# A change to a kernel

A Trainium2 kernel in Tile for eight cores. Each change is traced through the code before it is run; then its result is given, and at the end why.

## The reference

~~~python
import numpy as np
import jax
import jax.numpy as jnp
def _softmax(x, axis=-1):
    return jax.nn.softmax(x, axis=axis)
def _gelu(x):
    return jax.nn.gelu(x, approximate=True)
def _silu(x):
    return jax.nn.silu(x)
def _sigmoid(x):
    return jax.nn.sigmoid(x)
def _layernorm(x, axis=-1, eps=1e-05):
    m = jnp.mean(x, axis=axis, keepdims=True)
    v = jnp.var(x, axis=axis, keepdims=True)
    return (x - m) / jnp.sqrt(v + eps)
def _scatter_add(tgt, idx, src, axis=0):
    return tgt.at[idx].add(src)
def _segment_sum(src, seg, n):
    return jax.ops.segment_sum(src, seg, n)
kernel_name = 'mk_rec_standalone_d1_rec_r8_23d28b'
def setup_float32(seed: int=0):
    np.random.seed(seed)
    _w = jnp.asarray
    def _rec_inputs():
        import jax
        import jax.numpy as jnp
        _rk = jax.random.key(0)
        r_inputs = -0.000611745 + 1.00059 * jax.random.normal(jax.random.fold_in(_rk, 1), (2048, 39, 16), jnp.float32)
        return r_inputs
    r_inputs = _rec_inputs()
    def _L0_rec_setup():
        import jax, jax.numpy as jnp
        import numpy as np
        B, M, K = (512, 39, 16)
        CIN_LAYERS = [128, 128, 128]
        key = jax.random.key(0)
        ks = jax.random.split(key, 8)
        inputs = jax.random.normal(ks[0], (B, M, K), jnp.float32)
        params = {}
        h = M
        for i, f in enumerate(CIN_LAYERS):
            params[f'W{i}'] = jax.random.normal(ks[1 + 2 * i], (h * M, f), jnp.float32) * 0.05
            params[f'b{i}'] = jnp.zeros((f,), jnp.float32)
            h = f // 2
        out_size = sum((f // 2 for f in CIN_LAYERS))
        params['W_lin'] = jax.random.normal(ks[7], (out_size, 1), jnp.float32) * 0.05
        return {'inputs': inputs, **params}
    _L0_rec_all = _L0_rec_setup()
    _L0_rec_in = {k: v for k, v in _L0_rec_all.items() if k in ('W0', 'b0', 'W1', 'b1', 'W2', 'b2', 'W_lin')}
    del _L0_rec_all
    return {'r_inputs': r_inputs, 'L0_rec_W0': _L0_rec_in['W0'], 'L0_rec_b0': _L0_rec_in['b0'], 'L0_rec_W1': _L0_rec_in['W1'], 'L0_rec_b1': _L0_rec_in['b1'], 'L0_rec_W2': _L0_rec_in['W2'], 'L0_rec_b2': _L0_rec_in['b2'], 'L0_rec_W_lin': _L0_rec_in['W_lin']}
def reference_float32(r_inputs, L0_rec_W0, L0_rec_b0, L0_rec_W1, L0_rec_b1, L0_rec_W2, L0_rec_b2, L0_rec_W_lin):
    import jax
    import jax.numpy as jnp
    def _L0_rec_ref(inputs, W0, b0, W1, b1, W2, b2, W_lin):
        import jax, jax.numpy as jnp
        import numpy as np
        B, M, K = (512, 39, 16)
        CIN_LAYERS = [128, 128, 128]
        Ws = [W0, W1, W2]
        bs = [b0, b1, b2]
        x0 = inputs
        prev = inputs
        results = []
        for i, f in enumerate(CIN_LAYERS):
            h = prev.shape[1]
            Wr = Ws[i].reshape(h, M, f)
            z = jax.nn.relu(jnp.einsum('bhk,bmk,hmf->bfk', prev, x0, Wr) + bs[i][None, :, None])
            half = f // 2
            results.append(z[:, :half])
            prev = z[:, half:]
        pooled = jnp.sum(jnp.concatenate(results, axis=1), axis=-1)
        return pooled @ W_lin
    y = _L0_rec_ref(r_inputs, L0_rec_W0, L0_rec_b0, L0_rec_W1, L0_rec_b1, L0_rec_W2, L0_rec_b2, L0_rec_W_lin)
    return y
_drawn_inputs = setup_float32
def setup_float32(seed=0):
    import zlib
    import numpy as np
    out = dict(_drawn_inputs(seed))
    spreads = {'L0_rec_b0': (0.0, 0.1), 'L0_rec_b1': (0.0, 0.1), 'L0_rec_b2': (0.0, 0.458)}
    factors = {}
    for name, (base, spread) in spreads.items():
        noise = np.random.default_rng([zlib.crc32(name.encode()), seed]).standard_normal(out[name].shape)
        drawn = base * np.exp(spread * noise) if base else spread * noise
        out[name] = jnp.asarray(drawn.astype(out[name].dtype))
    for name, factor in factors.items():
        out[name] = (out[name] * factor).astype(out[name].dtype)
    return out
def setup_inputs():
    return {k: jnp.asarray(v).astype(jnp.bfloat16) for k, v in setup_float32(0).items()}
def reference(**inputs):
    out = reference_float32(**{k: v.astype(jnp.float32) for k, v in inputs.items()})
    return jax.tree.map(lambda v: v.astype(jnp.bfloat16), out)
~~~

## The kernel

This version passes the check below.

~~~python
import ml_dtypes
import numpy as np
import concourse.bass as bass
from concourse import mybir
BF = mybir.dt.bfloat16
F32 = mybir.dt.float32
AF = mybir.ActivationFunctionType
ALU = mybir.AluOpType
ET = mybir.EngineType
NC = 8
N = 512
T = 19
R6 = 12
G = 10
def input_shard_spec():
    return {"r_inputs": (("core_a", "core_b", "hbm"), None, None)}
def _blocks():
    rows = [(0, a, divmod(40 * a, 39)) for a in range(39)]
    for d in range(1, 21):
        rows += [(d, a, divmod(40 * a + d, 39)) for a in range(38 if d < 20 else 19)]
    assert len({tuple(sorted(p)) for _, _, p in rows}) == 780 == len(rows)
    return rows
POS = (6, 0, 1, 2, 3, 4, 5)
def _constants():
    rows = _blocks()
    sums = np.zeros((128, 7, 128), np.float32)
    fold = np.zeros((128, 7, 39), np.float32)
    incid = sorted({(POS[r // 128], d) for r, (d, _, _) in enumerate(rows)})
    place = np.full((76, len(incid)), -1000.0, np.float32)
    spans = []
    for i, (pos, e) in enumerate(incid):
        t = POS.index(pos)
        for r, (d, a, (h, m)) in enumerate(rows):
            if e != d:
                continue
            if d == 0:
                both = [a] * (a < 38) + [37 + a] * (a > 0)
            else:
                both = [a, a + 19 if d == 20 else 38 + (a + d - 1) % 38]
            for k in both:
                place[k, i] = r - 128 * t
        ps = [r - 128 * t for r in range(len(rows)) if rows[r][0] == e and 0 <= r - 128 * t < 128]
        spans.append((min(ps), max(ps) + 1))
    for r, (d, a, (h, m)) in enumerate(rows):
        t, p = divmod(r, 128)
        for q in {h, m}:
            for col in (p, 64 + p) if t == 6 else (p,):
                sums[q, t, col] = sums[64 + q, t, col] = 1.0
            if h != m:
                fold[p, POS[t], q] -= 1.0
        if h == m:
            fold[p, POS[t], h] += 2.0 if h in (0, 38) else 1.0
    bf = lambda v: np.ascontiguousarray(v.reshape(v.shape[0], -1)).astype(ml_dtypes.bfloat16)
    count = np.tile(np.arange(128, dtype=np.float32), (76, 1))
    place = np.concatenate([bf(count), place.view(ml_dtypes.bfloat16)], 1)
    fold = np.pad(fold.reshape(128, -1), [(0, 0), (0, 89)])
    return incid, spans, bf(np.eye(128, dtype=np.float32)), bf(sums), bf(fold), place
def kernel(tc, ins, outs):
    nc = tc.nc
    x, out = ins["r_inputs"], outs[0]
    W0, W1, W2 = (ins[f"L0_rec_W{i}"] for i in range(3))
    b0, b1, b2 = (ins[f"L0_rec_b{i}"] for i in range(3))
    wlin = ins["L0_rec_W_lin"]
    incid, spans, ident_np, sums_np, fold_np, place_np = _constants()
    ident_d = nc.inline_tensor(ident_np, name="c_ident")
    sums_d = nc.inline_tensor(sums_np, name="c_sums")
    fold_d = nc.inline_tensor(fold_np, name="c_fold")
    place_d = nc.inline_tensor(place_np, name="c_place")
    NI = len(incid)
    xd = nc.dram_tensor("xd", [40, 4 * N], BF)
    xe = nc.dram_tensor("xe", [40 * 16, 256], BF)
    xe_c = xe[:, :].rearrange("(m k) b -> m (k b)", k=16)
    with (
        tc.tile_pool(name="const", bufs=1) as cp,
        tc.tile_pool(name="bx", bufs=3) as bp,
        tc.tile_pool(name="prod", bufs=5) as pp,
        tc.tile_pool(name="sq", bufs=2) as sp,
        tc.tile_pool(name="act", bufs=3) as ap,
        tc.tile_pool(name="pz", bufs=3, space=bass.MemoryType.PSUM) as pz,
        tc.tile_pool(name="ps", bufs=2, space=bass.MemoryType.PSUM) as ps,
        tc.tile_pool(name="py", bufs=1, space=bass.MemoryType.PSUM) as py,
        tc.manual_schedule(engines={ET.PE, ET.Activation, ET.DVE, ET.SP, ET.Pool}),
    ):
        zero = cp.tile([128, N], BF, name="zero")
        xn = cp.tile([128, 2, 1024], BF, name="xn")
        ident = cp.tile([128, 128], BF, name="ident")
        sums = cp.tile([128, 7, 128], BF, name="sums")
        fold = cp.tile([128, 7 * 39 + 89], BF, name="fold")
        sym = cp.tile([76, NI, 128], BF, name="sym")
        place = cp.tile([76, 128 + 2 * NI], BF, name="place")
        wn = cp.tile([76, 21, 128], BF, name="wn")
        w1 = cp.tile([128, T + 1, 128], BF, name="w1")
        w2 = cp.tile([128, T, 64], BF, name="w2")
        w2m = cp.tile([128, 128], BF, name="w2m")
        bias_b = cp.tile([128, 3], BF, name="bias_b")
        bias = cp.tile([128, 3], F32, name="bias")
        wl = cp.tile([128, 2, 32], BF, name="wl")
        xT = cp.tile([128, NC, N], BF, name="xT")
        junk = cp.tile([128, 1], F32, name="junk")
        ones = cp.tile([128, 1], BF, name="ones")
        def w0_rows(first, step):
            return bass.AP(tensor=W0[:, :].tensor, offset=W0[:, :].offset + first * 128,
                           ap=[[40 * 128, 38], [step * 128, 21], [1, 128]])
        xv = lambda bt: x[bt * 128:(bt + 1) * 128].rearrange("b m k -> b (m k)")
        flat = lambda v: v.rearrange("p t f -> p (t f)")
        nc.sync.dma_start(out=place[:], in_=place_d[:, :])
        nc.scalar.dma_start(out=xn[:, 0, 0:624], in_=xv(0))
        nc.sync.dma_start(out=ident[:], in_=ident_d[:, :])
        nc.sync.dma_start(out=xn[:, 1, 0:624], in_=xv(1))
        nc.sync.dma_start(out=flat(sums[0:39]), in_=sums_d[0:39])
        nc.sync.dma_start(out=flat(sums[64:103]), in_=sums_d[0:39])
        nc.sync.dma_start(out=wn[0:38], in_=w0_rows(0, 1))
        nc.sync.dma_start(out=wn[38:76], in_=w0_rows(40, -1))
        nc.sync.dma_start(out=fold[:], in_=fold_d[:, :])
        nc.gpsimd.memset(sym[:, 0:12], 0.0)
        nc.vector.memset(zero[:], 0.0)
        nc.vector.memset(xn[:, :, 624:1024], 0.0)
        nc.vector.memset(wl[:], 0.0)
        nc.vector.memset(ones[:], 1.0)
        nc.vector.memset(w2m[:], 0.0)
        nc.vector.memset(sym[:, 12:NI], 0.0)
        where = place[:, 128:128 + 2 * NI].bitcast(F32)
        def place_sym(g):
            for i, (t, d) in enumerate(incid):
                if t // 4 == g:
                    lo, hi = spans[i]
                    for base in (0, 64) if t == POS[6] else (0,):
                        nc.vector.tensor_scalar(out=sym[:, i, base + lo:base + hi], in0=place[:, lo:hi],
                                                scalar1=where[:, i:i + 1], scalar2=None, op0=ALU.is_equal)
        place_sym(0)
        place_sym(1)
        nc.scalar.activation(junk[:], zero[:, 0:1], AF.Square)
        col = lambda v, a, n: v[a:a + n].unsqueeze(1)
        nc.gpsimd.dma_start(out=bias_b[:, 0:1], in_=col(b0, 0, 128))
        nc.gpsimd.dma_start(out=bias_b[:, 1:2], in_=col(b1, 0, 128))
        nc.gpsimd.dma_start(out=wl[:, 0, 0:1], in_=wlin[0:128])
        for half in range(2):
            r = slice(64 * half, 64 * half + 64)
            nc.gpsimd.dma_start(out=bias_b[r, 2:3], in_=col(b2, 0, 64))
            nc.gpsimd.dma_start(out=wl[r, 1, 0:1], in_=wlin[128:192])
        def warm_up(n):
            warm = py.tile([128, N], F32, name="warm", tag="z2")
            for i in range(n):
                nc.tensor.matmul(warm[:], zero[:, 0:128], zero[:], start=True, stop=True)
        warm_up(7)
        bx, bm = {}, {}
        def bx_tile(c):
            if c not in bx:
                bx[c] = bp.tile([128, T, N], BF, name="b")
            return bx[c]
        def load_b(c, spans=((0, 5), (5, 10), (10, 15), (15, 19))):
            b = bx_tile(c)
            for lo, hi in spans:
                for half in range(2):
                    src = (xd if c < 4 else xe_c)[half * 20 + lo:half * 20 + hi, c * N:(c + 1) * N]
                    nc.sync.dma_start(out=b[half * 64:(half + 1) * 64, lo:hi],
                                      in_=src.unsqueeze(0).to_broadcast([64, hi - lo, N]))
        def load_m(j):
            bm[j] = bp.tile([128, N], BF, name="bm", bufs=2)
            for i in range(2):
                c = 2 * j + i
                src = (xd if c < 4 else xe_c)[19:20, c * N:(c + 1) * N].to_broadcast([64, N])
                nc.sync.dma_start(out=bm[j][64 * i:64 * i + 64], in_=src)
        def spread(out, c, cols):
            for i in range(4):
                k, bt = divmod(c * 4 + i, 2)
                xk = xn[:, bt].rearrange("p (m k) -> p k m", k=16)[:, k]
                for half in range(2):
                    nc.tensor.matmul(out[half * 64:half * 64 + 64, i * 128:(i + 1) * 128], cols(xk, half), ident[:],
                                     is_transpose=True, start=True, stop=True, tile_position=(0, 64 * half))
        def make_b(c, t, n, pool, tag, eng):
            b = bx_tile(c)
            s = pool.tile([128, 2, N], BF, name="mb", tag=tag)
            for i in range(n):
                spread(s[:, i], c, lambda xk, half: xk[:, 20 * half + t + i:20 * half + t + i + 1].to_broadcast([128, 64]))
            if eng is nc.vector:
                nc.vector.tensor_copy(out=b[:, t:t + n], in_=s[:, 0:n])
            else:
                nc.scalar.activation(b[:, t:t + n], s[:, 0:n], AF.Copy)
        def transpose(c, n, pool, tag):
            pt = pool.tile([128, n, N], BF, name="pt", tag=tag)
            for i in range(n):
                spread(pt[:, i], c + i, lambda xk, half: xk)
            nc.scalar.activation(xT[:, c:c + n], pt[:], AF.Copy)
        xe_s = cp.tile([128, 5, 256], BF, name="xe_s")
        def transpose_all():
            pa = pz.tile([128, 4, 256], BF, name="pa", tag="z")
            pb = py.tile([128, 1, 256], BF, name="pb", tag="z2")
            for i in range(5):
                for bt in range(2):
                    out = (pa if i < 4 else pb)[:, i % 4, bt * 128:(bt + 1) * 128]
                    nc.tensor.matmul(out, xn[:, bt, i * 128:(i + 1) * 128], ident[:],
                                     is_transpose=True, start=True, stop=True)
            nc.scalar.activation(xe_s[:, 0:4], pa[:], AF.Copy)
            nc.scalar.activation(xe_s[:, 4:5], pb[:], AF.Copy)
        def load_xt(c, n):
            for half in range(2):
                nc.sync.dma_start(out=xT[64 * half:64 * half + 40, c:c + n].rearrange("p c n -> p (c n)"),
                                  in_=xe_c[:, c * N:(c + n) * N])
        def store_xd(c, n):
            nc.sync.dma_start(out=xd[:, c * N:(c + n) * N], in_=xT[0:40, c:c + n].rearrange("p c n -> p (c n)"))
        sq = {}
        def sums_burst(parts):
            for i0 in range(0, len(parts), 2):
                s = ps.tile([128, 2, N], F32, name="s", tag="s")
                for i, (c, t) in enumerate(parts[i0:i0 + 2]):
                    nc.tensor.matmul(s[:, i], sums[64 * i:64 * i + 39, t], xT[64 * i:64 * i + 39, c],
                                     start=True, stop=True, tile_position=(64 * i, 0))
                c, t = parts[i0]
                if c not in sq:
                    sq[c] = sp.tile([128, 6, N], BF, name="sq")
                nc.scalar.activation(sq[c][:, t:t + 2], s[:], AF.Square)
        def sums_last(j):
            s = py.tile([128, N], F32, name="sl", tag="z2")
            for i in range(2):
                nc.tensor.matmul(s[64 * i:64 * i + 64], sums[64 * i:64 * i + 39, 6, 0:64],
                                 xT[64 * i:64 * i + 39, 2 * j + i], start=True, stop=True,
                                 tile_position=(64 * i, 64 * i))
            sq["last", j] = sp.tile([128, N], BF, name="sq6")
            nc.scalar.activation(sq["last", j][:], s[:], AF.Square)
        sf = [cp.tile([128, N], F32, name=f"sf{i}") for i in range(2)]
        for v in sf:
            nc.gpsimd.memset(v[:], 0.0)
        def gather_last(pairs):
            for h, op in ((7, ALU.bypass), (27, ALU.add)):
                for j in pairs:
                    for i in range(2):
                        c = 2 * j + i
                        nc.gpsimd.dma_start(out=sf[j % 2][64 * i:64 * i + R6], accum_op=op,
                                            in_=xe_c[h:h + R6, c * N:(c + 1) * N])
        def sums_part(j, part):
            a, b = 2 * j, 2 * j + 1
            if b < NC:
                tiles = [(c, t) for c in (a, b) for t in range(6)]
                sums_burst(tiles[4 * part:4 * part + 4])
                if part == 2 and j == 1:
                    sums_last(j)
                elif part == 2:
                    sq["last", j] = sp.tile([128, N], BF, name="sq6")
                    nc.scalar.activation(sq["last", j][:], sf[j % 2][:], AF.Square)
        wh = cp.tile([128, 7, 128], BF, name="wh")
        st = {}
        def evict_prev(z, layer, fast=False):
            a = ap.tile([128, N], BF, name=f"a{layer}")
            bcol = bias[:, layer:layer + 1]
            nc.scalar.activation(a[64:128], z[64:128], AF.Relu, bias=bcol[64:128])
            if fast:
                nc.vector.tensor_copy(out=a[0:64], in_=a[64:128])
            else:
                nc.scalar.activation(a[0:64], z[64:128], AF.Relu, bias=bcol[64:128])
            return a
        def evict_out(z, layer, r01):
            nc.scalar.activation(r01[64 * layer:64 * layer + 64], z[0:64], AF.Relu, bias=bias[0:64, layer:layer + 1])
        def evict(z, layer, r01):
            a = evict_prev(z, layer)
            evict_out(z, layer, r01)
            return a
        L0 = (1, 2, 3, 4, 5, 0)
        def l0_six(c, order=L0, z=None):
            first = z is None
            if first:
                z = pz.tile([128, N], F32, name="z", tag="z")
            for n, t in enumerate(order):
                nc.tensor.matmul(z[:], wh[:, POS[t]], sq[c][:, t], start=first and n == 0, stop=False)
            return z
        def l0_last(c, z, stop=True):
            i = c % 2
            nc.tensor.matmul(z[:], wh[64 * i:64 * i + 64, POS[6]], sq["last", c // 2][64 * i:64 * i + 64],
                             start=False, stop=stop, tile_position=(64 * i, 0))
        def r01_tile():
            return ap.tile([128, N], BF, name="r01", bufs=NC)
        def l0_out(c, z):
            r01 = r01_tile()
            st[c] = (evict(z, 0, r01), r01)
        W1v = W1[:, :].rearrange("(h m) f -> h m f", m=39)
        W2v = W2[:, :].rearrange("(h m) f -> h m f", m=39)
        transpose(0, 1, pz, "z")
        store_xd(0, 1)
        transpose(1, 1, pz, "z")
        nc.sync.dma_start(out=w1[0:64], in_=W1v[:, 0:20])
        nc.sync.dma_start(out=w1[64:128, 0:19], in_=W1v[:, 20:39])
        nc.sync.dma_start(out=w1[64:128, 19], in_=W1v[:, 19])
        store_xd(1, 1)
        sums_burst([(0, 0), (0, 1), (0, 2), (0, 3)])
        make_b(0, 0, 2, pz, "z", nc.vector)
        load_b(0, [(2, 5), (5, 10), (10, 15), (15, 19)])
        load_m(0)
        load_b(1)
        nc.vector.tensor_copy(out=bias[:], in_=bias_b[:])
        pw = [pz.tile([128, 4, 128], F32, name="pw", tag="z") for _ in range(2)]
        def symmetrize(g):
            for i, (t, d) in enumerate(incid):
                if t // 4 == g:
                    nc.tensor.matmul(pw[g][:, t % 4], sym[:, i], wn[:, d], start=i == 0 or incid[i - 1][0] != t,
                                     stop=i == NI - 1 or incid[i + 1][0] != t)
            n = 4 - g
            nc.vector.tensor_scalar(out=wh[:, 4 * g:4 * g + n], in0=pw[g][:, 0:n], scalar1=0.5, scalar2=None,
                                    op0=ALU.mult)
        symmetrize(0)
        sums_burst([(0, 4), (0, 5)])
        sums_last(0)
        symmetrize(1)
        sums_burst([(1, 0), (1, 1)])
        z = l0_six(0, (1, 2, 3))
        pf = py.tile([128, 128], F32, name="pf", tag="z2")
        for t in range(7):
            nc.tensor.matmul(pf[:], fold[:, 39 * t:39 * t + 128], wh[:, t], start=t == 0, stop=t == 6)
        nc.vector.tensor_copy(out=wh[0:39, POS[0]], in_=pf[0:39])
        sums_burst([(1, 2), (1, 3)])
        l0_last(0, z, False)
        l0_six(0, (4, 5), z)
        nc.tensor.matmul(z[:], wh[:, POS[0]], sq[0][:, 0], start=False, stop=True)
        a00, r00 = evict_prev(z, 0, True), r01_tile()
        st[0] = (a00, r00)
        sums_burst([(1, 4), (1, 5)])
        def products(a, b, lo, n):
            p = pp.tile([128, G, N], BF, name="p")
            nc.vector.tensor_tensor(out=p[:, 0:n], in0=b[:, lo:lo + n],
                                    in1=a[:].unsqueeze(1).to_broadcast([128, n, N]), op=ALU.mult)
            return [(p, i) for i in range(n)]
        def mm1(z, p, lo, n, first, last):
            for i in range(n):
                q, k = p[lo + i]
                nc.tensor.matmul(z[:], w1[:, lo + i], q[:, k], start=first and i == 0, stop=last and i == n - 1)
        def shared(prev):
            am = ap.tile([128, N], BF, name="am")
            for i in range(2):
                r = slice(64 * i, 64 * i + 64)
                nc.gpsimd.dma_start(out=am[r], in_=prev[i][r])
            return am
        def product_m(j, am):
            p = pp.tile([128, N], BF, name="pm", bufs=2)
            nc.vector.tensor_tensor(out=p[:], in0=bm[j][:], in1=am[:], op=ALU.mult)
            return p
        def mm1_m(z, i, p, first, last):
            r = slice(64 * i, 64 * i + 64)
            nc.tensor.matmul(z[:], w1[r, T], p[r], start=first, stop=last, tile_position=(64 * i, 0))
        def layer1(j, between):
            c0, c1 = 2 * j, 2 * j + 1
            am = shared((st[c0][0], st[c1][0]))
            if j == 1:
                gather_last((2, 3))
            zs = [pz.tile([128, N], F32, name="z", tag="z") for _ in range(2)]
            p = products(st[c0][0], bx[c0], 0, 10) + products(st[c0][0], bx[c0], 10, 9)
            pm = product_m(j, am)
            mm1(zs[0], p, 0, T, True, False)
            mm1_m(zs[0], 0, pm, False, True)
            mm1_m(zs[1], 1, pm, True, False)
            a0 = evict(zs[0], 1, st[c0][1])
            between()
            p = products(st[c1][0], bx[c1], 0, 10) + products(st[c1][0], bx[c1], 10, 9)
            mm1(zs[1], p, 0, T, False, True)
            return a0, evict(zs[1], 1, st[c1][1])
        def layer0(j):
            zs = [l0_six(c) for c in (2 * j, 2 * j + 1)]
            for i, z in enumerate(zs):
                l0_last(2 * j + i, z)
            prev = [evict_prev(z, 0) for z in zs]
            for i, z in enumerate(zs):
                st[2 * j + i] = (prev[i], r01_tile())
                evict_out(z, 0, st[2 * j + i][1])
        def layer1_start():
            a0, r0 = st[0]
            zc = pz.tile([128, N], F32, name="z", tag="z")
            z1 = l0_six(1, (1, 0, 2, 3))
            pt = py.tile([128, 2, N], BF, name="pt", tag="z2")
            spread(pt[:, 0], 2, lambda xk, half: xk)
            l0_six(1, (4, 5), z1)
            l0_last(1, z1)
            a1, r1 = evict_prev(z1, 0), r01_tile()
            evict_out(z, 0, r0)
            evict_out(z1, 0, r1)
            for lo, n in ((0, 5), (5, 5), (10, 5), (15, 4)):
                p = [None] * lo + products(a0, bx[0], lo, n)
                mm1(zc, p, lo, n, lo == 0, False)
                if lo == 0:
                    spread(pt[:, 1], 3, lambda xk, half: xk)
                    nc.scalar.activation(xT[:, 2:4], pt[:], AF.Copy)
                    store_xd(2, 2)
            pm = pp.tile([128, N], BF, name="pm", bufs=2)
            nc.vector.tensor_tensor(out=pm[0:64], in0=bm[0][0:64], in1=a0[0:64], op=ALU.mult)
            mm1_m(zc, 0, pm, False, True)
            st[1] = (a1, r1)
            out0 = evict_prev(zc, 1)
            evict_out(zc, 1, r0)
            nc.sync.dma_start(out=w2[0:64], in_=W2v[:, 0:19, 0:64])
            nc.sync.dma_start(out=w2[64:128], in_=W2v[:, 20:39, 0:64])
            for half in range(2):
                r = slice(64 * half, 64 * half + 64)
                nc.sync.dma_start(out=w2m[r, r], in_=W2v[:, 19, 0:64])
            zd = pz.tile([128, N], F32, name="z", tag="z")
            mm1(zd, products(a1, bx[1], 0, 5), 0, 5, True, False)
            nc.vector.tensor_tensor(out=pm[64:128], in0=bm[0][64:128], in1=a1[64:128], op=ALU.mult)
            mm1_m(zd, 1, pm, False, False)
            sums_part(1, 0)
            mm1(zd, [None] * 5 + products(a1, bx[1], 5, 5), 5, 5, False, False)
            transpose_all()
            load_b(2, [(0, 5)])
            nc.sync.dma_start(out=xe[:, :].rearrange("(i p) b -> p i b", p=128), in_=xe_s[:])
            load_b(2, [(5, 10)])
            load_xt(4, 2)
            load_b(2, [(10, 15), (15, 19)])
            sums_part(1, 1)
            pa = products(out0, bx[0], 0, 5)
            for lo, n in ((10, 5), (15, 4)):
                p = [None] * lo + products(a1, bx[1], lo, n)
                mm1(zd, p, lo, n, False, lo == 15)
            prev = evict_prev(zd, 1)
            pa += products(out0, bx[0], 5, 7) + products(out0, bx[0], 12, 7)
            sums_part(1, 2)
            evict_out(zd, 1, r1)
            return pa, out0, prev
        def layer2(z2, pa, pb, lo, hi, stop=False):
            for t in range(lo, hi):
                for i, p in enumerate((pa, pb)):
                    q, n = p[t]
                    nc.tensor.matmul(z2[64 * i:64 * i + 64], w2[:, t], q[:, n], start=t == 0,
                                     stop=stop and t == T - 1, tile_position=(0, 64 * i))
        def layer2_out(z2):
            r2 = ap.tile([128, N], BF, name="r2", bufs=NC // 2)
            nc.scalar.activation(r2[:], z2[:], AF.Relu, bias=bias[:, 2:3])
            return r2
        def z2_tile():
            return py.tile([128, N], F32, name="z2", tag="z2")
        pooled = []
        for j in range(NC // 2):
            c0, c1 = 2 * j, 2 * j + 1
            last = j + 1 == NC // 2
            def between():
                sums_part(j + 1, 2)
                if not last:
                    load_b(c0 + 2)
            if j == 0:
                pa, a0, a1 = layer1_start()
            else:
                a0, a1 = layer1(j, between)
                pa = products(a0, bx[c0], 0, 10) + products(a0, bx[c0], 10, 9)
            am = shared((a0, a1))
            pooled += [(st[c0][1], 0), (st[c1][1], 0)]
            if not last:
                layer0(j + 1)
                load_m(j + 1)
                load_b(c1 + 2)
                if j == 0:
                    load_xt(6, 2)
                sums_part(j + 2, 0)
                pb = products(a1, bx[c1], 0, 10) + products(a1, bx[c1], 10, 9)
                pm = product_m(j, am)
                z2 = z2_tile()
                layer2(z2, pa, pb, 0, T)
                sums_part(j + 2, 1)
                nc.tensor.matmul(z2[:], w2m[:], pm[:], start=False, stop=True)
                pooled.append((layer2_out(z2), 1))
        y4 = ps.tile([128, 256], F32, name="y4", tag="s")
        pieces = [(r, w, k) for r, w in pooled for k in range(2)]
        for i, (r, w, k) in enumerate(pieces):
            g = i % 4
            nc.tensor.matmul(y4[32 * g:32 * g + 32], wl[:, w], r[:, k * 256:(k + 1) * 256],
                             start=i < 4, stop=i >= len(pieces) - 4, tile_position=(0, 32 * g))
        ysum = cp.tile([128, 256], BF, name="ysum")
        ylow = cp.tile([128, 256], BF, name="ylow")
        nc.scalar.activation(ysum[:], y4[:], AF.Copy)
        pb = []
        warm_up(4)
        z2 = z2_tile()
        for lo, n in ((0, 2), (2, 3), (5, 4), (9, 4), (13, 3), (16, 2), (18, 1)):
            pb += products(a1, bx[c1], lo, n)
            layer2(z2, pa, pb, lo, lo + n, True)
            if lo == 9:
                pm = product_m(j, am)
                nc.tensor.matmul(z2[:], w2m[:], pm[:], start=False, stop=False)
        nc.vector.tensor_tensor(out=ylow[:], in0=y4[:], in1=ysum[:], op=ALU.subtract)
        r2 = layer2_out(z2)
        yps = ps.tile([1, 256], F32, name="yps", tag="s")
        nc.tensor.matmul(yps[:], ones[:], ysum[:], start=True, stop=False)
        nc.tensor.matmul(yps[:], ones[:], ylow[:], start=False, stop=False)
        for k in range(2):
            nc.tensor.matmul(yps[:], wl[:, 1, 0:1], r2[:, k * 256:(k + 1) * 256], start=False, stop=k == 1)
        y = cp.tile([1, 256], BF, name="y")
        nc.scalar.activation(y[:], yps[:], AF.Copy)
        every = cp.tile([1, 8, 256], BF, name="every")
        with tc.collective(replica_groups=[list(range(8))], shared_outs=[every[:]], sems=1) as cc:
            (recv,) = cc.sems
            cc.remote_dma_broadcast_einops(every[:], y[:], remote_sem=recv, repeat="R p f -> S p R f")
            cc.wait_inc(recv, 16, acquire=[every[:]])
        nc.sync.dma_start(out=out[:, :].rearrange("(o r f) u -> o r (f u)", o=1, r=8), in_=every[:])
~~~

## The check

Each version is built for the chip and then run in the instruction-level simulator with its race detector on. The run must end, and the outputs must be finite and agree with the reference within bounds. A version can fail by a data race, a semaphore race, a deadlock, NaN or inf, wrong values, a read of memory that it has not written, or a refusal by the build. The simulator fills memory that was never written with NaN and refuses most reads of bytes that still belong to an earlier tile. Tile gives a tile its slot at its first write; tiles of one tag take their slots in the order in which the code first writes them, while other ready work may be reordered; a deadlock over slots is found when the kernel is built.

## Change 1, to the kernel above

~~~diff
--- before.py
+++ after.py
@@ -11,7 +11,8 @@
 N = 512
 T = 19
 R6 = 12
-G = 10
+G = 8
+Q = 3
 def input_shard_spec():
     return {"r_inputs": (("core_a", "core_b", "hbm"), None, None)}
 def _blocks():
@@ -221,13 +222,12 @@
         sf = [cp.tile([128, N], F32, name=f"sf{i}") for i in range(2)]
         for v in sf:
             nc.gpsimd.memset(v[:], 0.0)
-        def gather_last(pairs):
-            for h, op in ((7, ALU.bypass), (27, ALU.add)):
-                for j in pairs:
-                    for i in range(2):
-                        c = 2 * j + i
-                        nc.gpsimd.dma_start(out=sf[j % 2][64 * i:64 * i + R6], accum_op=op,
-                                            in_=xe_c[h:h + R6, c * N:(c + 1) * N])
+        def gather_last(pairs, h, op):
+            for j in pairs:
+                for i in range(2):
+                    c = 2 * j + i
+                    nc.gpsimd.dma_start(out=sf[j % 2][64 * i:64 * i + R6], accum_op=op,
+                                        in_=xe_c[h:h + R6, c * N:(c + 1) * N])
         def sums_part(j, part):
             a, b = 2 * j, 2 * j + 1
             if b < NC:
@@ -318,6 +318,14 @@
             nc.vector.tensor_tensor(out=p[:, 0:n], in0=b[:, lo:lo + n],
                                     in1=a[:].unsqueeze(1).to_broadcast([128, n, N]), op=ALU.mult)
             return [(p, i) for i in range(n)]
+        def products_pool(a, b):
+            q = pp.tile([128, Q, N], BF, name="q", bufs=3)
+            for i in range(Q):
+                nc.gpsimd.tensor_tensor(out=q[:, i], in0=b[:, T - Q + i], in1=a[:], op=ALU.mult)
+            return [(q, i) for i in range(Q)]
+        def products_all(a, b):
+            q = products_pool(a, b)
+            return products(a, b, 0, G) + products(a, b, G, T - Q - G) + q
         def mm1(z, p, lo, n, first, last):
             for i in range(n):
                 q, k = p[lo + i]
@@ -338,17 +346,15 @@
         def layer1(j, between):
             c0, c1 = 2 * j, 2 * j + 1
             am = shared((st[c0][0], st[c1][0]))
-            if j == 1:
-                gather_last((2, 3))
             zs = [pz.tile([128, N], F32, name="z", tag="z") for _ in range(2)]
-            p = products(st[c0][0], bx[c0], 0, 10) + products(st[c0][0], bx[c0], 10, 9)
+            p = products_all(st[c0][0], bx[c0])
             pm = product_m(j, am)
             mm1(zs[0], p, 0, T, True, False)
             mm1_m(zs[0], 0, pm, False, True)
             mm1_m(zs[1], 1, pm, True, False)
             a0 = evict(zs[0], 1, st[c0][1])
             between()
-            p = products(st[c1][0], bx[c1], 0, 10) + products(st[c1][0], bx[c1], 10, 9)
+            p = products_all(st[c1][0], bx[c1])
             mm1(zs[1], p, 0, T, False, True)
             return a0, evict(zs[1], 1, st[c1][1])
         def layer0(j):
@@ -410,12 +416,12 @@
             sums_part(1, 2)
             evict_out(zd, 1, r1)
             return pa, out0, prev
-        def layer2(z2, pa, pb, lo, hi, stop=False):
+        def layer2(z2, pa, pb, lo, hi, stop=None):
             for t in range(lo, hi):
                 for i, p in enumerate((pa, pb)):
                     q, n = p[t]
                     nc.tensor.matmul(z2[64 * i:64 * i + 64], w2[:, t], q[:, n], start=t == 0,
-                                     stop=stop and t == T - 1, tile_position=(0, 64 * i))
+                                     stop=t + 1 == stop, tile_position=(0, 64 * i))
         def layer2_out(z2):
             r2 = ap.tile([128, N], BF, name="r2", bufs=NC // 2)
             nc.scalar.activation(r2[:], z2[:], AF.Relu, bias=bias[:, 2:3])
@@ -434,7 +440,9 @@
                 pa, a0, a1 = layer1_start()
             else:
                 a0, a1 = layer1(j, between)
-                pa = products(a0, bx[c0], 0, 10) + products(a0, bx[c0], 10, 9)
+                pa = products_all(a0, bx[c0])
+            if j < 2:
+                gather_last((2, 3), 7 + 20 * j, ALU.add if j else ALU.bypass)
             am = shared((a0, a1))
             pooled += [(st[c0][1], 0), (st[c1][1], 0)]
             if not last:
@@ -444,7 +452,7 @@
                 if j == 0:
                     load_xt(6, 2)
                 sums_part(j + 2, 0)
-                pb = products(a1, bx[c1], 0, 10) + products(a1, bx[c1], 10, 9)
+                pb = products_all(a1, bx[c1])
                 pm = product_m(j, am)
                 z2 = z2_tile()
                 layer2(z2, pa, pb, 0, T)
@@ -460,15 +468,20 @@
         ysum = cp.tile([128, 256], BF, name="ysum")
         ylow = cp.tile([128, 256], BF, name="ylow")
         nc.scalar.activation(ysum[:], y4[:], AF.Copy)
-        pb = []
         warm_up(4)
         z2 = z2_tile()
-        for lo, n in ((0, 2), (2, 3), (5, 4), (9, 4), (13, 3), (16, 2), (18, 1)):
-            pb += products(a1, bx[c1], lo, n)
-            layer2(z2, pa, pb, lo, lo + n, True)
+        pq = dict(zip(range(T - Q, T), products_pool(a1, bx[c1])))
+        for lo, n in ((0, 2), (2, 3), (5, 4), (9, 3), (12, 2), (14, 1), (15, 1)):
+            pq.update(zip(range(lo, lo + n), products(a1, bx[c1], lo, n)))
+            if lo == 15:
+                layer2(z2, pa, pq, T - 1, T)
+            layer2(z2, pa, pq, lo, lo + n, T - Q)
             if lo == 9:
                 pm = product_m(j, am)
                 nc.tensor.matmul(z2[:], w2m[:], pm[:], start=False, stop=False)
+                layer2(z2, pa, pq, T - 3, T - 2)
+            if lo == 12:
+                layer2(z2, pa, pq, T - 2, T - 1)
         nc.vector.tensor_tensor(out=ylow[:], in0=y4[:], in1=ysum[:], op=ALU.subtract)
         r2 = layer2_out(z2)
         yps = ps.tile([1, 256], F32, name="yps", tag="s")
~~~

### Trace

1. Hunks in order.
   - `G` goes 10 to 8 and `Q = 3` is new: the shape of tag "p" in pool "prod".
   - `gather_last` takes `h, op` and does one accumulate pass per call over `sf[0]`, `sf[1]`, reading `xe_c`.
   - `products_pool` and `products_all`: new tag "q", three slots of [128, 3, 512] BF, multiplied on Pool.
   - `layer1` loses its `gather_last` at `j == 1`; both product lists become `products_all`.
   - `layer2`'s `stop` becomes an index.
   - The main loop uses `products_all` for `pa` and `pb`, and issues `gather_last` after layer 1, with h = 7 bypass at j = 0 and h = 27 add at j = 1.
   - The tail has a dict `pq`, new chunks and a new matmul order.

2. Space and indices of "p" and "q". "p" held 5 × 10,240 bytes per partition and now holds 5 × 8,192 = 40,960. "q" adds 3 × 3,072 = 9,216. The sum falls by 1,024 bytes. `products(a, b, 0, 8)` gives entries 0..7, `products(a, b, 8, 8)` gives 8..15, and q covers `T - Q + i` = 16, 17, 18: nineteen entries, in the order `mm1` and `layer2` index. `layer1_start` asks for at most n = 7, within the new 8.

3. Is the Pool multiply legal? `q[:, i]`, `b[:, T - Q + i]` and `a[:]` are [128, 512] bf16 in SBUF, so the ban on PSUM operands for that engine is not touched. The bytes of `b` come from `load_b`'s span (15, 19), those of `a` from `evict_prev`, under those names. Pool lanes read the same partitions that ScalarE or DMA wrote, across engines, which Tile's semaphores cover. No Pool multiply reads another Pool instruction's output here.

4. Can the slots of "q" lock? At j = 1 the first writes are q(c0), q(c1), q(pa), q(pb). The fourth reuses c0's slot, whose last readers are the `mm1(zs[0], ...)` matmuls, earlier on PE. At j = 2, q(c0) takes the slot of c1 of j = 1, q(c1) takes that of pa, whose reader `layer2` of j = 1 is earlier. At j = 3 the tail's q is the fourth again and reuses c0's. Every release precedes its taker in code order.

5. Slots of "p". At j = 0 `pa` holds three (5, 7, 7) and `pb` takes two more: five. At j = 1 the four of layer 1 follow `layer2` of j = 0; `pa` and `pb` need slots freed by `mm1`. In the tail, `pa` holds two, chunks 0, 2 and 5 fill the other three, chunk 9 takes chunk 0's slot after `layer2(z2, pa, pq, 0, 2, 16)`, and chunks 12, 14 and 15 follow likewise. No cycle.

6. Slots of "b" with the new Pool readers. `load_b(4)` in `between` at j = 1 takes bx[1], last read by `pb` of j = 0, whose q is issued earlier on Pool. `load_b(5)` takes bx[2], last read by `pa` of j = 1, also earlier. The SP queue waits only for work that does not wait on it.

7. Does the tail accumulate each t once? Chunks give 0..1, 2..4, 5..8, 9..11, 12..13, 14, 15. T-3 = 16 follows chunk 9, 17 follows chunk 12, and 18 goes just before t = 15. `start` falls on t = 0 only, for both halves. `stop` is t + 1 == 16, the last issued; the T-1 call has `stop=None`, never equal. For j < 3 `stop` stays None and the `w2m` matmul ends the group. `pq` holds keys 16..18 before any use. All nineteen terms are present.

8. The split `gather_last`. Who reads `sf`? `sums_part(j, 2)` for j ≥ 2: `nc.scalar.activation(sq["last", j][:], sf[j % 2][:], AF.Square)`. The needed content is the sum of rows 7..18 and rows 27..38, one row pair per entry (the d = 20 block, h plus m). The old code issued both passes at the head of `layer1(1)`.

9. Running the order by hand. At j = 0, `layer1_start` stores `xe` by SP, then `gather_last((2, 3), 7, bypass)` follows it in code, so sf[0] and sf[1] get rows 7..18 for c = 4, 5 and 6, 7. `sums_part(2, 0)` and `sums_part(2, 1)` at j = 0 use only `xT`. At j = 1, `layer1(1, between)` runs first. Inside it, `between()` calls `sums_part(j + 1, 2)` = `sums_part(2, 2)`. There b = 5 < 8, the case `part == 2 and j == 1` is false since j is 2, and the `elif` squares sf[0]. Only after `layer1` returns, and after `pa`, comes `gather_last((2, 3), 27, ALU.add)`.

10. So could the add still land before the Square? Tile takes its dependencies from the order of the code: the Square is traced before the add, so the add is a later write to bytes already read and must wait for the Square. There is no race and no unwritten read: sf[0] was zeroed by `memset` and then filled by the bypass pass. The Square sees x_h alone in every schedule. For the other pair, `sums_part(3, 2)` sits in `between` at j = 2, after the add; sf[1] is right.

11. Who consumes it? `layer0(2)` at j = 1 runs `l0_last(4, z)` and `l0_last(5, z)` with `sq["last", 2]`. For 12 of 780 rows the input is x_h² rather than (x_h + x_m)². `fold` still subtracts the row's weight on the squares of h and m, so the products x_h·x_m of these pairs vanish and a spurious x_m² term is left over.

12. Size. Weights of 0.05 halve in symmetrised pairs to about 0.035; the missing 2·x_h·x_m + x_m² has a root mean square near 2.6, so twelve rows give about 0.3 in z, against a z of about 1.9. That is some 17 % on chunks 4 and 5. A chunk holds two values of k over 256 batch rows, so four of sixteen k values of every output row are off, and the error passes on into layers 1 and 2. The output error is several percent up to about ten percent, far beyond bf16 rounding. Values stay finite.

13. Remaining places. `shared` on Pool now follows q(pa) and the gather DMAs; this costs time only, since its inputs are evicted earlier. The gather of j = 0 writes sf after the Pool memsets, tracked by Tile. The bypass and add passes on sf[1] are ordered by the same tracking.

14. Weighing. Slots, operands, flags and indices close. One fault is left, certain on every schedule: the second accumulate pass at j = 1 is issued after the Square of sf[0] that needs it. It raises no race and no hang, so the run should end with finite values and fail the comparison. The only doubt is the looseness of the bounds.

Verdict before the run: it gives wrong values (chance of passing: 4 in 100).

### Result

The version gave wrong values.

~~~text
AssertionError: relative error 8.789509e-02 > 2e-2
assert 0.08789509028278158 < 0.02
~~~

## Trying a fix

Steps 9 to 12 already found this fault. The relative error 8.789509e-02, against the bound 2e-2, comes from the Square of `sf[0]` in `sums_part(2, 2)` preceding the add of rows 27..38. That pass must stand before `between()` in `layer1(1)`.

~~~diff
--- before.py
+++ after.py
@@ -347,4 +347,6 @@
             c0, c1 = 2 * j, 2 * j + 1
             am = shared((st[c0][0], st[c1][0]))
+            if j == 1:
+                gather_last((2, 3), 27, ALU.add)
             zs = [pz.tile([128, N], F32, name="z", tag="z") for _ in range(2)]
             p = products_all(st[c0][0], bx[c0])
@@ -442,6 +444,6 @@
                 a0, a1 = layer1(j, between)
                 pa = products_all(a0, bx[c0])
-            if j < 2:
-                gather_last((2, 3), 7 + 20 * j, ALU.add if j else ALU.bypass)
+            if j == 0:
+                gather_last((2, 3), 7, ALU.bypass)
             am = shared((a0, a1))
             pooled += [(st[c0][1], 0), (st[c1][1], 0)]
~~~

The bypass pass stays after layer 1 at j = 0, and the add now precedes both Squares of `sf` in code, so each square gets the sum of its row pair. No tile or slot changes. The Pool queue issues the add before q(c0), and the add waits only for the bypass pass, which nothing later holds. The failed run had ended without a race or deadlock. A smaller second value error hidden below the first is the main doubt. Chance of passing: 94 in 100.

The patched version passed the check.

The run confirms that each Square of `sf` now meets the finished sum, and the outputs agree within 2e-2; no chip ran it. The patch cures the fault. The two passes stay split, but the add gives up its place after `layer1(1)` and stands ahead of q(c0) in the Pool queue. It could also stand after `layer1_start` at j = 0, behind the bypass pass. The rest of the change was not tested alone.

## Why change 1 failed

The deciding rule is that Tile takes its dependencies from code order: a read is given the writes traced before it, and an add traced later waits for that read. The finished sum is therefore needed in the code before `between()` of `layer1(1)`.

In the first kernel both passes stood at `if j == 1:` near the head of `layer1`, which protected the Square.

A chip would give wrong values too (not run): the program itself squares an incomplete sum.

The trace in hindsight. The forecast was right. Step 9 decided it by running `between()` at j = 1, and step 10 showed that code order makes the result certain.

The recount agrees: "p" plus "q" shrinks by 1,024 bytes, the missing term has root mean square √7 ≈ 2.65, and twelve rows at weight 0.035 give about 0.32. Step 12 expected several to about ten percent, and the measured 8.8 percent against 2 settles the doubt of step 14 about loose bounds. No race, deadlock or refusal stopped the run, as steps 4 to 6 and 10 expected. The patched version then passed with the rest of the change in place, so no second fault lay behind the first in this check.

To carry over. When an accumulation into one buffer is split into passes issued at different loop trips, run the loop by hand, callbacks such as `between` included, and check that the last pass stands in the code before every read of the finished sum.
